# A change to a kernel

A Trainium2 kernel in raw Bass. Each change is traced through the code before it is run; then its result is given, and at the end why.

## The inputs

The reference program's inputs, by name, type and shape:

~~~text
x: float32 [4, 256, 128]
cond_1024: float32 [4, 128]
L0_cond_W_mod: float32 [128, 768]
L0_cond_b_mod: float32 [768]
L0_cond_W_qkv: float32 [128, 3072]
L0_cond_W_out: float32 [1024, 128]
L0_cond_b_out: float32 [128]
L0_cond_W1: float32 [128, 512]
L0_cond_b1: float32 [512]
L0_cond_W2: float32 [512, 128]
L0_cond_b2: float32 [128]
L1_cond_w_norm1: float32 [128]
L1_cond_t1_w1: float32 [128, 128]
L1_cond_t1_b1: float32 [128]
L1_cond_t1_w2: float32 [128, 256]
L1_cond_t1_b2: float32 [256]
L1_cond_w_norm2: float32 [128]
L1_cond_t2_w1: float32 [128, 128]
L1_cond_t2_b1: float32 [128]
L1_cond_t2_w2: float32 [128, 256]
L1_cond_t2_b2: float32 [256]
L1_cond_wq: float32 [128, 128]
L1_cond_bq: float32 [128]
L1_cond_wk: float32 [128, 128]
L1_cond_bk: float32 [128]
L1_cond_wv: float32 [128, 128]
L1_cond_bv: float32 [128]
L1_cond_wo: float32 [128, 128]
L1_cond_bo: float32 [128]
L1_cond_w_gate: float32 [128, 512]
L1_cond_w_up: float32 [128, 512]
L1_cond_w_down: float32 [512, 128]
L2_cond_wi: float32 [128, 128]
L2_cond_ni: float32 [128]
L2_cond_wf: float32 [128, 128]
L2_cond_nf: float32 [128]
L2_cond_wg: float32 [128, 128]
L2_cond_ng: float32 [128]
L2_cond_wo: float32 [128, 128]
L2_cond_no_: float32 [128]
L2_cond_gn: float32 [128]
L2_cond_wm1: float32 [1024, 128]
L2_cond_nm1: float32 [128]
L2_cond_wm2: float32 [128, 512]
L2_cond_nm2: float32 [512]
L2_cond_wa0: float32 [128, 128]
L2_cond_na0: float32 [128]
L2_cond_wa1: float32 [1152, 128]
L2_cond_na1: float32 [128]
L2_cond_wa2: float32 [128, 576]
L2_cond_na2: float32 [576]
L2_cond_wa3: float32 [768, 128]
L2_cond_ba3: float32 [768]
L2_cond_na3: float32 [128]
L2_cond_wr: float32 [768]
L2_cond_wa4: float32 [768, 768]
L2_cond_ba4: float32 [768]
L2_cond_na4: float32 [768]
L3_cond_norm_g: float32 [128]
L3_cond_norm_b: float32 [128]
L3_cond_Wq: float32 [128, 128]
L3_cond_bq: float32 [128]
L3_cond_Wk: float32 [128, 128]
L3_cond_bk: float32 [128]
L3_cond_Wv: float32 [128, 128]
L3_cond_bv: float32 [128]
L3_cond_emb_W: float32 [128, 256]
L3_cond_emb_b: float32 [256]
L3_cond_sn_g: float32 [128]
L3_cond_sn_b: float32 [128]
L3_cond_out_W: float32 [128, 128]
L3_cond_out_b: float32 [128]
~~~

## The kernel

This version passes the check below. Parts that the changes do not touch are left out, as marked.

~~~python
import concourse.bass as bass
import numpy as np
from concourse import mybir
from contextlib import ExitStack
F32 = mybir.dt.float32
BF16 = mybir.dt.bfloat16
F32R = mybir.dt.float32r
ALU = mybir.AluOpType
ACT = mybir.ActivationFunctionType
AX = mybir.AxisListType.X
P = 128
NB, SEQ = 4, 256
QT = SEQ // P
TT_ = NB * QT
TOK = NB * SEQ
H = 16
DH0, DH1 = 64, 8
INNER = H * DH0
FF = 512
ADA = 576
AC = 96
OUT6 = 6 * P
MAGIC = 12582912.0
def columns(sizes):
    at, n = {}, 0
    for name, size in sizes:
        at[name] = (n, n + size)
# ... lines 28 to 32 left out
W2, W2N = columns([("wa0", P), ("wa1", 2 * ADA), ("wa3", OUT6), ("wa4", 6 * OUT6), ("wi", P), ("wf", P),
                   ("wg", P), ("wo", P), ("wm1", 2 * FF), ("wm2", FF)])
W3, W3N = columns([("qkv", 3 * P), ("out", P), ("emb", 2 * P)])
COL, COLN = columns([("c", NB), ("b_mod", 6), ("b1", 4), ("t1b1", 1), ("t1b2", 2), ("t2b1", 1), ("t2b2", 2),
                     ("wn1", 1), ("wn2", 1), ("embb", 2), ("ng", 1), ("nb", 1), ("sng", 1), ("snb", 1), ("bk3", 1)])
ROW, ROWN = columns([("gates", 2 * P), ("b_out", P), ("b2", P), ("bqkv1", 3 * P), ("bo1", P), ("ni", P),
# ... lines 39 to 42 left out
QUANT = [("wa0", P * P), ("wa1", 2 * ADA * P), ("wa2", ADA * P), ("wa3", OUT6 * P), ("wa4", OUT6 * OUT6),
         ("wi", P * P), ("wf", P * P), ("wg", P * P), ("wo", P * P), ("wm1", 2 * FF * P), ("wm2", FF * P)]
QI = {name: n for n, (name, _) in enumerate(QUANT)}
TABLES = [("cos", QT * 2 * DH1), ("sin", QT * 2 * DH1), ("hmask", H), ("ident", P), ("blocks", P),
          ("sel", NB * P), ("inv_n", 11)]
def cond_seq_kernel(nc, x, w0, w1, w2, wa2, w3, col, row, adr, tab, out):
    ctx = ExitStack()
    with ctx:
        sems = {}
        def S(name):
            if name not in sems:
                sems[name] = ctx.enter_context(nc.semaphore(name))
            return sems[name]
        def sb(name, shape, dt=F32):
            return ctx.enter_context(nc.sbuf_tensor(name, shape, dt))
# ... lines 58 to 60 left out
        cols, rows = sb("cols", [P, COLN]), sb("rows", [P, ROWN])
        adrs = sb("adrs", [NB, ADRN])
        TAB, TABN = columns(TABLES)
        tabs = sb("tabs", [P, TABN])
        ident = tabs[:, slice(*TAB["ident"])]
        identb = sb("identb", [P, P], BF16)
        ones = sb("ones", [P, P])
        halves = sb("halves", [P, 8])
        def part(t, at, name, a=0, b=None):
            s, e = at[name]
            return t[:, s + a:(e if b is None else s + b)]
        xs = sb("xs", [P, TT_, P])
        xn = sb("xn", [P, TT_, P])
        tab_ = sb("tab_", [P, 2 * TT_, P])
        ta, tb = tab_[:, 0:TT_, :], tab_[:, TT_:2 * TT_, :]
        xT = sb("xT", [P, TOK])
        big = sb("big", [P, 4 * TOK])
        bns = sb("bns", [P, TT_, 6])
        mv = sb("mv", [P, TT_, 2])
        rstd = sb("rstd", [P, TT_])
# ... lines 81 to 87 left out
        def views(area, *named):
            found, n = [], 0
            for shape in named:
                size = int(np.prod(shape))
                v = area[:, n:n + size]
                if len(shape) > 1:
                    names = "abc"[:len(shape)]
                    v = v.rearrange(f"p ({' '.join(names)}) -> p {' '.join(names)}",
                                    **{k: d for k, d in zip(names, shape)})
                found.append(v)
                n += size
            return found
        nmax = sb("nmax", [P, 2, QT])
        rsum = sb("rsum", [P, 2, QT, 4])
        rrec = sb("rrec", [P, QT, 4])
# ... lines 103 to 110 stand in the diff
        qmx = xn[:, 0, :]
        km = sb("km", [P, NB])
        ks = sb("ks", [P, NB])
        AREA = 14848
        def placed(name, shape, dt=F32):
            return ctx_area.enter_context(nc.sbuf_tensor(name, shape, dt))
# ... lines 117 to 124 left out
        prob1 = tab_[:, 0:12, :].rearrange("p (s q a) d -> p s q (a d)", s=3, q=QT)
        qka = big[:, 2 * TOK:4 * TOK].rearrange("p (i t d) -> p i t d", i=2, t=QT)
        area = sb("area", [P, AREA])
        kTm, qT, vs, prob, pT, att, aT = views(
            area[:, :], (H, SEQ), (8, SEQ), (QT, INNER), (3, QT, SEQ), (2, QT, SEQ), (QT, INNER), (8, SEQ))
# ... lines 130 to 135 stand in the diff
        ctx3 = area[:, 13824:14336].rearrange("p (b d) -> p b d", b=NB)
        w2q = w0s[:, :].bitcast(BF16)[:, 0:W2N]
        wa2q = w0s[0:AC, :].bitcast(BF16)[:, W2N:W2N + 6 * P]
        bank = [ctx.enter_context(nc.psum_tensor(f"bank{i}", [P, 512], F32)) for i in range(8)]
        bankb = [b[:, :].bitcast(BF16) for b in bank]
        block = ctx.enter_context(nc.Block())
        def bview(ap, n, inner):
            return ap.unsqueeze(len(ap.shape)).to_broadcast(list(ap.shape) + [inner])
        def row_bc(r, n):
            return r.unsqueeze(1).to_broadcast([r.shape[0], n, r.shape[1]])
# ... lines 146 to 156 stand in the diff
            if name == "wa2":
                return wa2q[:, ch * P + lo:ch * P + hi]
            width = {"wa0": P, "wa1": 2 * ADA, "wa3": OUT6, "wa4": OUT6}[name]
            return part(w2q, W2, name, ch * width + lo, ch * width + hi)
        def splits(width):
# ... lines 162 to 174 left out
        def masked_key(n):
            r, g, at = 32 * (n % 4), n % H // 4, n // H * SEQ
# ... lines 177 to 201 left out
        def _(pool):
# ... lines 203 to 208 left out
                pool.tensor_tensor(t, t, halves[0:rows_, 0:n], ALU.pow).then_inc(S("rstd"), 1)
# ... lines 210 to 216 left out
            steps = [0]
            def whole_weights(name, lo=0, hi=None):
                j = QI[name]
                r = AC if name == "wa2" else P
                src = wa2s[:, :] if name == "wa2" else part(w2s, W2, name)
                dst = wa2q[:, :] if name == "wa2" else part(w2q, W2, name)
                src, dst = src[:, lo:hi], dst[:, lo:hi]
                pool.tensor_scalar(src, src, wscale[0:r, j:j + 1], MAGIC, ALU.mult, ALU.add).then_inc(S("wq_step"), 1)
                pool.wait_ge(S("wq_step"), steps[0] + 1)
                pool.tensor_scalar(src, src, MAGIC, 1.0, ALU.subtract, ALU.min).then_inc(S("wq_step"), 1)
                pool.wait_ge(S("wq_step"), steps[0] + 2)
                steps[0] += 2
                return pool.tensor_scalar(dst, src, -1.0, None, ALU.max)
            for name in ("wa0", "wa1", "wa2", "wa3"):
                whole_weights(name).then_inc(S("wq"), 1)
            for c, name in enumerate(("wa0", "wa1", "wa2", "wa3", "wr", "wa4")):
                power(name, NB, a4s[:, 2:3], 1)
                w = whole_weights("wa4", c * OUT6, (c + 1) * OUT6)
                if c == 5:
                    w.then_inc(S("wq"), 1)
# ... lines 237 to 243 stand in the diff
            def acti(o, i, f, **kw):
                return nc.scalar.activation(o, i, f, **kw)
            act.wait_ge(S("col_in"), 16)
            acti(silu_c[:, :], part(cols, COL, "c"), ACT.Silu).then_inc(S("silu_c"), 1)
            def modulated(tag, scale, bias):
                for b in range(NB):
                    act.wait_ge(S("normed_T"), 2 * TURNED.index(tag) + b // 2 + 1)
                    acti(xT[:, b * SEQ:(b + 1) * SEQ], bank[6 + b // 2][:, (b % 2) * SEQ:(b % 2 + 1) * SEQ],
                         ACT.Identity, scale=scale(b), bias=bias(b)).then_inc(S("xT"), 1)
# ... lines 253 to 263 left out
            act.sem_inc(S("a0_exp"), 2)
            with act.Fori(0, NB) as b:
                for u in range(4):
                    act.wait_ge(S("a0_qmm"), b * 4 + u + 1)
                    acti(qT[:, 2 * u:2 * u + 2, :], bank[6 + u % 2][:, :], ACT.Copy,
                         scale=float(DH0) ** -0.5).then_inc(S("a0_q"), 1)
# ... lines 270 to 290 left out
            for name, _ in QUANT:
                j = QI[name]
                r = AC if name == "wa2" else P
                src = wa2s[:, :] if name == "wa2" else part(w2s, W2, name)
# ... lines 295 to 298 left out
            for b in range(NB):
                for i, x_ in enumerate((ta, tb)):
# ... lines 301 to 303 left out
                    acti(hi_of(i), x_[:, b * QT:(b + 1) * QT, :].rearrange("p t (h d) -> p (t h) d", d=DH1)
                         .unsqueeze(2).to_broadcast([P, QT * H, 2, DH1]), ACT.Copy).then_inc(S("a1_hi"), 1)
                act.wait_ge(S("a1_qT"), b + 1)
                for c in range(2):
                    acti(qaT[:, 2 * c:2 * c + 2, b * SEQ:(b + 1) * SEQ], bank[4 * (b % 2) + c][:, :],
                         ACT.Copy).then_inc(S("a1_q"), 1)
            act.sem_inc(S("a1_exp"), 2)
            act.wait_ge(S("adr_in"), 16)
            for n in range(NH):
                core_exp(A1, n, n % 3, n % 2, (n // 4) % 2, n % 4, n // 4 if n % 4 == 0 else None)
                if n + H < NH:
                    dst, src = masked_key(n + H)
                    acti(dst, src, ACT.Copy).then_inc(S("a1_kM"), 1)
                if n == WEAVE["wa0"] - 3:
                    acti(a4[:, 0, 0:P], part(adrs, ADR, "c"), ACT.Silu).then_inc(S("silu_row"), 1)
                if n == WEAVE["wa2"] - 1:
                    act.wait_ge(S("ada_y"), 2)
                    acti(a4[:, 0, 0:ADA], a4[:, 2, 0:ADA], ACT.Silu).then_inc(S("silu_row"), 1)
# ... lines 322 to 361 stand in the diff
                acti(fT[:, half * 512:half * 512 + 512], bank[half][:, :], ACT.Identity,
                     bias=part(cols, COL, "bk3")).then_inc(S("l3_k"), 1)
            act.wait_ge(S("l3_kmax"), 1)
            for b in range(NB):
                acti(fT[:, b * SEQ:(b + 1) * SEQ], fT[:, b * SEQ:(b + 1) * SEQ], ACT.Exp, bias=km[:, b:b + 1],
                     accum_out=ks[:, b:b + 1]).then_inc(S("l3_kexp"), 1)
            act.wait_ge(S("l3_qsub"), 1)
            acti(ta[:, :, :], ta[:, :, :], ACT.Exp).then_inc(S("l3_qexp"), 1)
            for half in range(2):
                act.wait_ge(S("l3_kT"), half + 1)
                acti(tb[:, 4 * half:4 * half + 4, :], two(half), ACT.Copy).then_inc(S("l3_kt"), 1)
            for half in range(2):
                act.wait_ge(S("l3_qT"), half + 1)
                acti(xT[:, half * 512:half * 512 + 512], bank[4 + half][:, :], ACT.Copy).then_inc(S("l3_q"), 1)
            for half in range(2):
                act.wait_ge(S("l3_y"), half + 1)
                acti(ta[:, 4 * half:4 * half + 4, :], two(half), ACT.Copy).then_inc(S("l3_ys"), 1)
            for b in range(NB):
                act.wait_ge(S("normed_T"), 2 * TURNED.index("n3y") + b // 2 + 1)
                acti(xT[:, b * SEQ:(b + 1) * SEQ], bank[6 + b // 2][:, (b % 2) * SEQ:(b % 2 + 1) * SEQ],
                     ACT.Silu, scale=emb3[:, 0, b:b + 1], bias=emb3[:, 1, b:b + 1]).then_inc(S("xT"), 1)
        @block.tensor
        def _(pe):
            mm = nc.tensor.matmul
# ... lines 386 to 399 left out
            def transposes(done, src=xn, banks=(6, 7)):
                for t in range(TT_):
                    m = nc.tensor.transpose(bank[banks[t // 4]][:, (t % 4) * P:(t % 4 + 1) * P], src[:, t, :], ident)
                    if t % 4 == 3:
                        m.then_inc(S(done), 1)
# ... lines 405 to 566 left out
            def ada_product(name, pieces):
                n, r, width = ADA_SHAPE[name]
# ... lines 569 to 587 left out
            for i in range(NH + 3):
                if i < NH:
                    g, at = i % H // 4, i // H * SEQ
# ... lines 591 to 604 left out
                    m.then_inc(S("a1_aTmm"), 1)
            for t in range(TT_):
                pe.wait_ge(S("a1_aT"), t // 4 + 1)
                m = mm(bank[t // 4][:, (t % 4) * P:(t % 4 + 1) * P], xT[:, t * P:(t + 1) * P], part(w1s, W1, "wo"),
# ... lines 609 to 616 stand in the diff
                    pe.wait_ge(S("xT"), 3 * NB + 2 * half + 2)
                if u == 6:
                    pe.wait_ge(S("xT"), 4 * NB)
                if u >= 8:
                    pe.wait_ge(S("m1_u"), (u - 8) // 2 + 1)
                m = mm(bank[u % 8][:, :], part(w1s, W1, "up" if up else "gate", j * P, (j + 1) * P),
# ... lines 623 to 690 stand in the diff
                pe.wait_ge(S("xT"), 4 * NB + 2 * half + 2)
                mm(bank[half][:, :], part(w3s, W3, "qkv", 2 * P, 3 * P), xT[:, half * 512:half * 512 + 512],
                   start=True, stop=True).then_inc(S("l3_kmm"), 1)
            for t in range(TT_):
                mm(bank[2 + t // 2][:, (t % 2) * 2 * P:(t % 2 + 1) * 2 * P], xT[:, t * P:(t + 1) * P],
# ... lines 696 to 726 left out
        def _(dve):
            V = nc.vector
            chain = [0]
            def link(ins):
                chain[0] = chain[0] + 1
                ins.then_inc(S("dve_step"), 1)
                dve.wait_ge(S("dve_step"), chain[0])
            def tt(o, a, b, op=ALU.mult):
                return V.tensor_tensor(o, a, b, op)
            def ts(o, a, s1, s2, op0, op1=ALU.bypass):
                return V.tensor_scalar(o, a, s1, s2, op0, op1) if s2 is not None else V.tensor_scalar(o, a, s1, None, op0)
            def by_tile(v):
                return v.unsqueeze(2).to_broadcast([P, v.shape[1], P])
            def layer_norm(tag, src, eps):
                for t in range(TT_):
                    m = V.bn_stats(bns[:, t, :], src[:, t, :])
                link(m)
                for t in range(TT_):
                    m = V.bn_aggr(mv[:, t, :], bns[:, t, :])
                link(m)
                ts(rstd[:, :], mv[:, :, 1], eps, None, ALU.add).then_inc(S("variance"), 1)
                dve.wait_ge(S("rstd"), POWERS.index(tag) + 1)
                for t in range(TT_):
                    m = ts(xn[:, t, :], src[:, t, :], mv[:, t, 0:1], rstd[:, t:t + 1], ALU.subtract, ALU.mult)
                m.then_inc(S("normed"), 1)
                dve.wait_ge(S("normed"), NORMS.index(tag) + 1)
            def rms(tag, src, scratch, width, eps):
                link(tt(scratch, src, src))
# ... lines 755 to 771 stand in the diff
            dve.wait_ge(S("x_in"), 16)
            layer_norm("n0a", xs, 1e-5)
            dve.wait_ge(S("tab_in"), 16)
            V.tensor_copy(identb[:, :], ident).then_inc(S("identb"), 1)
# ... lines 776 to 778 left out
            ts(mod0[:, 1:5:3, :], mod0[:, 1:5:3, :], 1.0, None, ALU.add).then_inc(S("mod0"), 1)
# ... lines 780 to 809 left out
            with dve.Fori(0, NB) as b:
                V.tensor_copy(xTb[:, :], xT[:, bass.ds(b * SEQ, SEQ)]).then_inc(S("a0_xTb"), 1)
                for u in range(4):
                    dve.wait_ge(S("a0_kmm"), b * 4 + u + 1)
                    src = bank[6 + u % 2][:, :].rearrange("p (c k) -> p c k", c=2)
# ... lines 815 to 871 left out
            turned = big[:, TT_ * 2 * P:TT_ * 4 * P].rearrange("p (i t d) -> p i t d", i=2, t=TT_)
# ... lines 873 to 905 left out
            for n in range(H):
                dst, src = masked_key(n)
# ... lines 908 to 944 left out
            def weave(i):
                for name in ADA_NAMES:
                    s = i - WEAVE[name]
                    n, r, width = ADA_SHAPE[name]
# ... lines 949 to 990 left out
            for u in range(8):
                dve.wait_ge(S("m1_mm"), 2 * u + 2)
                dve.wait_ge(S("m1_g"), u + 1)
                j, half = u % 4, u // 4
                o = big[:, j * TOK + half * 512:j * TOK + half * 512 + 512]
                tt(o, o, bank[(2 * u + 1) % 8][:, :]).then_inc(S("m1_u"), 1)
# ... lines 997 to 1093 stand in the diff
                src = bank[2 + t // 2][:, (t % 2) * 2 * P:(t % 2 + 1) * 2 * P]
                tt(ta[:, t, :], src[:, 0:P], part(rows, ROW, "bqv3", 0, P), ALU.add)
                m = tt(big[:, t * P:(t + 1) * P], src[:, P:2 * P], part(rows, ROW, "bqv3", P, 2 * P), ALU.add)
            m.then_inc(S("l3_v"), 1)
            dve.wait_ge(S("l3_k"), 2)
# ... lines 1099 to 1103 left out
            tt(qh, qh, qmx[:, :].unsqueeze(2).to_broadcast([P, TT_ * H, DH1]), ALU.subtract).then_inc(S("l3_qsub"), 1)
# ... lines 1105 to 1107 left out
            tt(qh, qh, qmx[:, :].unsqueeze(2).to_broadcast([P, TT_ * H, DH1])).then_inc(S("l3_qsoft"), 1)
# ... lines 1109 to 1124 left out
def shape_tables():
    at, n = columns(TABLES)
# ... lines 1127 to 1133 left out
    scale = np.float32(DH1) ** np.float32(-0.5)
# ... lines 1135 to 1148 left out
def kernel(**inputs):
# ... lines 1150 to 1160 left out
    wa2 = L(2, "wa2").T.reshape(6, AC, P).transpose(1, 0, 2).reshape(AC, -1)
# ... lines 1162 to 1169 left out
    rows = np.concatenate([bm[2 * P:3 * P], bm[5 * P:], L(0, "b_out"), L(0, "b2"), L(1, "bq"), L(1, "bk"),
# ... lines 1171 to 1183 left out
~~~

## The check

Each version is built for the chip and then run in the instruction-level simulator with its race detector on. The run must end, and the outputs must be finite and agree with the reference within bounds. A version can fail by a data race, a semaphore race, a deadlock, NaN or inf, wrong values, a read of memory that it has not written, or a refusal by the build. The simulator fills memory that was never written with NaN and refuses most reads of bytes that still belong to an earlier tile.

## Change 1, to the kernel above

~~~diff
--- before.py
+++ after.py
@@ -103,8 +103,6 @@
         wsum = sb("wsum", [P, len(QUANT)])
         wclip = sb("wclip", [P, len(QUANT)])
         wscale = sb("wscale", [P, len(QUANT)])
-        am = sb("am", [P, 4, TT_])
-        asc = sb("asc", [P, 4, TT_])
         a4s = sb("a4s", [NB, 8])
         a4q = sb("a4q", [NB, OUT6], BF16)
         a4T = sb("a4T", [P, 6, NB], BF16)
@@ -130,6 +128,12 @@
         par, fT, fTm = views(area[:, :], (NB, OUT6), (TOK,), (TT_, P))
         areab = area[:, :].bitcast(BF16)
         qi, qiT, hq, hqT = views(areab[:, 2 * 9728:], (3, TT_, P), (3, TOK), (QT, FF), (2, 4, P))
+        u3, = views(area[:, 5120:], (2, 3 * 4 * P))
+        u3 = u3.rearrange("p h (j t d) -> p h j t d", j=3, t=4)
+        hidn, = views(area[:, 5120:], (TT_, FF))
+        junk, = views(areab[:, 2 * 9216:], (2, FF))
+        dev2, sq, top2, am2, qs = views(area[:, 14336:], (7, TT_), (7, TT_), (2, 12), (2, 12), (2, 12))
+        top2, am2, qs = (v.rearrange("p h (j t) -> p h j t", j=3) for v in (top2, am2, qs))
         xTb, yb = tb[:, 0:QT, :].rearrange("p a b -> p (a b)"), tb[:, 4:4 + QT, :]
         a4 = big[0:NB, 0:3 * 2 * ADA].rearrange("p (a n) -> p a n", a=3)
         params = adrs[:, 0:OUT6]
@@ -146,11 +150,19 @@
         def two(i, w=512):
             return bank[i][:, :].rearrange("p (t d) -> p t d", d=P)
         ADA_NAMES = ["wa0", "wa1", "wa2", "wa3", "wa4"]
-        POWERS = ["n0a", "n0b", "n1a", "wa0", "wa1", "wa2", "wa3", "wr", "wa4", "n1b", "n2a", "r2a", "o2", "r2o",
-                  "n2b", "r2b", "r2h", "n3", "n3y"]
-        NORMS = ["n0a", "n0b", "n1a", "n1b", "n2a", "n2b", "n3", "n3y"]
+        POWERS = ["n0a", "n0b", "n1a", "wa0", "wa1", "wa2", "wa3", "wr", "wa4", "n1b", "n3", "n3y"]
+        NORMS = ["n0a", "n0b", "n1a", "n1b", "n3", "n3y"]
         TURNED = ["n0a", "n0b", "n1a", "n1b", "n3", "n3y"]
-        QUANTS = ["h2_q", "h2_q", "h2_q", "o2q", "m2q"]
+        DEVIATIONS = {"n2a": (1e-6, P), "h2": (1e-8, P), "oo": (1e-5, P), "o2": (1e-8, P), "n2b": (1e-6, P),
+                      "m2": (1e-8, P), "hh": (1e-8, FF)}
+        SQUARED = [tag for tag in DEVIATIONS if tag[0:2] != "n2"]
+        WHOLE = [("wi", 0), ("wg", 0), ("wf", 0), ("wf", 1), ("wi", 1), ("wg", 1), ("wo", 0), ("wo", 1),
+                 ("wm1", 0), ("wm1", 1)]
+        PLACE = {"wi": 0, "wf": 1, "wg": 2, "wo": 0, "wm1": 0}
+        def half_of(half):
+            return range(4 * half, 4 * half + 4)
+        def nth(tags, tag, half):
+            return 2 * list(tags).index(tag) + half + 1
         ADA_SHAPE = {"wa0": (1, P, P), "wa1": (1, P, 2 * ADA), "wa2": (6, AC, P), "wa3": (1, P, OUT6),
                      "wa4": (6, P, OUT6)}
         def ada_weight(name, ch, lo, hi):
@@ -237,7 +249,25 @@
             for name in ("wi", "wf", "wg", "wo", "wm1", "wm2"):
                 whole_weights(name).then_inc(S("wq"), 1)
             power("n1b", P, rstd[:, :], TT_)
-            for tag in ("n2a", "r2a", "o2", "r2o", "n2b", "r2b", "r2h", "n3", "n3y"):
+            for n, (tag, (eps, width)) in enumerate(DEVIATIONS.items()):
+                for half in range(2):
+                    r = dev2[:, n, 4 * half:4 * half + 4]
+                    if tag in SQUARED:
+                        pool.wait_ge(S("l2_square"), nth(SQUARED, tag, half))
+                        pool.tensor_scalar(r, sq[:, n, 4 * half:4 * half + 4], 1.0 / width, eps, ALU.mult,
+                                           ALU.add).then_inc(S("l2_variance"), 1)
+                    else:
+                        pool.wait_ge(S("l2_stats"), nth(("n2a", "n2b"), tag, half))
+                        pool.tensor_scalar(r, mv[:, 4 * half:4 * half + 4, 1], eps, None, ALU.add
+                                           ).then_inc(S("l2_variance"), 1)
+                    pool.wait_ge(S("l2_variance"), 2 * n + half + 1)
+                    pool.tensor_tensor(r, r, halves[:, 0:4], ALU.pow).then_inc(S("l2_rstd"), 1)
+                if tag == "m2":
+                    for t in range(TT_):
+                        pool.wait_ge(S("m2_h"), t + 1)
+                        pool.tensor_tensor(hidn[:, t, :], big[:, t * FF:(t + 1) * FF], part(rows, ROW, "nm2"),
+                                           ALU.mult).then_inc(S("m2_hn"), 1)
+            for tag in ("n3", "n3y"):
                 power(tag, P, rstd[:, :], TT_)
         @block.scalar
         def _(act):
@@ -322,40 +352,96 @@
             for half in range(2):
                 act.wait_ge(S("a1_aTmm"), half + 1)
                 acti(xT[:, half * 512:half * 512 + 512], bank[6 + half][:, :], ACT.Copy).then_inc(S("a1_aT"), 1)
+            for b in range(NB):
+                act.wait_ge(S("par_mm"), b + 1)
+                for s in range(2):
+                    m = acti(par[:, b, s * 384:(s + 1) * 384], bank[2 + 2 * (b % 2) + s][:, 0:384], ACT.Copy)
+                m.then_inc(S("par"), 1)
             modulated("n1b", lambda b: ada1[:, 2, b:b + 1], lambda b: ada1[:, 3, b:b + 1])
             for u in range(8):
                 act.wait_ge(S("m1_mm"), 2 * u + 1)
                 j, half = u % 4, u // 4
                 acti(big[:, j * TOK + half * 512:j * TOK + half * 512 + 512], bank[(2 * u) % 8][:, :],
                      ACT.Gelu).then_inc(S("m1_g"), 1)
-            def quantised_T(tag, js):
-                for j in js:
-                    act.wait_ge(S("whole_T"), QUANTS.index(tag) + j + 1)
-                    acti(qiT[:, j, :], bankb[j], ACT.Copy).then_inc(S("whole_Ts"), 1)
-            quantised_T("h2_q", range(3))
-            act.wait_ge(S("h2_pre"), 1)
-            acti(tb[:, :, :], tb[:, :, :], ACT.Silu).then_inc(S("h2_silu_i"), 1)
-            act.wait_ge(S("h2_pre"), 3)
-            acti(fTm[:, :, :], fTm[:, :, :], ACT.Silu).then_inc(S("h2_silu_g"), 1)
-            acti(ta[:, :, :], ta[:, :, :], ACT.Sigmoid).then_inc(S("h2_sig"), 1)
+            def squares(tag, half, src):
+                n, count = list(DEVIATIONS).index(tag), nth(SQUARED, tag, half)
+                if count > 2:
+                    act.wait_ge(S("l2_square"), count - 2)
+                for t in half_of(half):
+                    m = acti(junk[:, half, (t % 4) * P:(t % 4 + 1) * P], src(t), ACT.Square,
+                             accum_out=sq[:, n, t:t + 1])
+                m.then_inc(S("l2_square"), 1)
+            def turned(k):
+                name, half = WHOLE[k]
+                act.wait_ge(S("whole_T"), k + 1)
+                acti(qiT[:, PLACE[name], half * 512:half * 512 + 512], bankb[6 + k % 2][:, 0:512],
+                     ACT.Copy).then_inc(S("whole_Ts"), 1)
+            def product(n, dst, f):
+                name, half = WHOLE[n]
+                act.wait_ge(S("h2_mm"), n + 1)
+                for t in half_of(half):
+                    m = acti(dst[:, t, :], two(n)[:, t % 4, :], f, scale=am2[:, half, PLACE[name], t % 4:t % 4 + 1])
+                m.then_inc(S("h2_act"), 1)
+            for half in range(2):
+                act.wait_ge(S("l2_ready"), half + 1)
+                squares("h2", half, lambda t: xn[:, t, :])
+            for k in range(6):
+                name, half = WHOLE[k]
+                if k % 3 == 0:
+                    act.wait_ge(S("l2_scale"), half + 1)
+                for t in range(4):
+                    o = u3[:, half, PLACE[name], t, :]
+                    m = acti(o, o, ACT.Copy, scale=qs[:, half, PLACE[name], t:t + 1])
+                m.then_inc(S("h2_scaled"), 1)
+            for k in range(3):
+                turned(k)
+            product(0, tb, ACT.Silu)
+            product(1, fTm, ACT.Silu)
+            for k in range(3, 6):
+                turned(k)
+            product(2, ta, ACT.Sigmoid)
+            product(3, ta, ACT.Sigmoid)
             for half in range(2):
                 act.wait_ge(S("h2_fT"), half + 1)
-                acti(fT[:, half * 512:half * 512 + 512], bank[half][:, :], ACT.Copy).then_inc(S("h2_fTs"), 1)
+                acti(fT[:, half * 512:half * 512 + 512], bank[2 + half][:, :], ACT.Copy).then_inc(S("h2_fTs"), 1)
+            product(4, tb, ACT.Silu)
+            product(5, fTm, ACT.Silu)
             for half in range(2):
                 act.wait_ge(S("h2_oT"), half + 1)
-                acti(xn[:, 4 * half:4 * half + 4, :], two(4 + half), ACT.Copy).then_inc(S("h2_o"), 1)
-            quantised_T("o2q", [0])
-            quantised_T("m2q", [0])
-            act.wait_ge(S("m2_am"), 1)
-            for t in range(TT_):
-                act.wait_ge(S("m2_mm"), t + 1)
-                acti(big[:, t * FF:(t + 1) * FF], bank[2 * (t % 2) + 2][:, :], ACT.Silu,
-                     scale=am[:, 0, t:t + 1]).then_inc(S("m2_silu"), 1)
-            for t in range(TT_):
-                act.wait_ge(S("m2_hq"), t + 1)
-                acti(hq[:, t % 2, :], big[:, t * FF:(t + 1) * FF], ACT.Copy).then_inc(S("m2_hqs"), 1)
+                squares("oo", half, lambda t: two(6 + half)[:, t % 4, :])
+            for half in range(2):
+                act.wait_ge(S("l2_ready"), 3 + half)
+                squares("o2", half, lambda t: xn[:, t, :])
+            for k in (6, 7):
+                turned(k)
+            for half in range(2):
+                act.wait_ge(S("l2_ready"), 5 + half)
+                squares("m2", half, lambda t: xn[:, t, :])
+            for k in (8, 9):
+                turned(k)
+            def hidden_squares(t):
+                act.wait_ge(S("m2_h"), t + 1)
+                if t >= 2:
+                    act.wait_ge(S("m2_square"), t - 1)
+                m = acti(junk[:, t % 2, :], big[:, t * FF:(t + 1) * FF], ACT.Square,
+                         accum_out=sq[:, 6, t:t + 1])
+                m.then_inc(S("m2_square"), 1)
+                if t % 4 == 3:
+                    act.wait_ge(S("m2_square"), t + 1)
+                    act.sem_inc(S("l2_square"), 1)
+            def hidden_turned(t):
                 act.wait_ge(S("m2_hqT"), t + 1)
                 acti(hqT[:, t % 2, :, :], bankb[t % 2][:, 0:512], ACT.Copy).then_inc(S("m2_hqTs"), 1)
+            act.wait_ge(S("l2_square"), 2 * len(SQUARED) - 2)
+            for t in range(TT_ + 1):
+                if t < TT_:
+                    act.wait_ge(S("m2_mm"), t + 1)
+                    acti(big[:, t * FF:(t + 1) * FF], bank[2 * (t % 2) + 2][:, :], ACT.Silu,
+                         scale=am2[:, t // 4, 0, t % 4:t % 4 + 1]).then_inc(S("m2_silu"), 1)
+                if t >= 1:
+                    hidden_squares(t - 1)
+            for t in range(TT_):
+                hidden_turned(t)
             modulated("n3", lambda b: part(cols, COL, "ng"), lambda b: part(cols, COL, "nb"))
             for half in range(2):
                 act.wait_ge(S("l3_kmm"), half + 1)
@@ -609,8 +695,17 @@
                        start=True, stop=True)
                 if t % 4 == 3:
                     m.then_inc(S("a1_ymm"), 1)
+            pe.wait_ge(S("par_rows"), 1)
+            for b in range(NB):
+                if b >= 2:
+                    pe.wait_ge(S("par"), b - 1)
+                for s in range(2):
+                    m = mm(bank[2 + 2 * (b % 2) + s][:, 0:384], part(tabs, TAB, "sel", b * P, (b + 1) * P)[0:NB, :],
+                           params[:, s * 384:(s + 1) * 384], start=True, stop=True)
+                m.then_inc(S("par_mm"), 1)
             pe.wait_ge(S("normed"), NORMS.index("n1b") + 1)
             transposes("normed_T")
+            pe.wait_ge(S("par"), NB)
             for u in range(16):
                 half, j, up = u // 8, (u % 8) // 2, u % 2
                 if u in (0, 8):
@@ -623,68 +718,72 @@
                        xT[:, half * 512:half * 512 + 512], start=True, stop=True)
                 m.then_inc(S("m1_mm"), 1)
             down("m1_ymm", w1s, W1, "down", lambda half: pe.wait_ge(S("m1_u"), 8))
-            pe.wait_ge(S("par_rows"), 1)
-            for b in range(NB):
-                for s in range(2):
-                    m = mm(bank[2 + 2 * (b % 2) + s][:, 0:384], part(tabs, TAB, "sel", b * P, (b + 1) * P)[0:NB, :],
-                           params[:, s * 384:(s + 1) * 384], start=True, stop=True)
-                m.then_inc(S("par_mm"), 1)
-                if b == 1:
-                    pe.wait_ge(S("par"), 2)
-            def quantised_T(tag, js):
-                for j in js:
-                    pe.wait_ge(S("whole"), QUANTS.index(tag) + j + 1)
-                    for t in range(TT_):
-                        m = nc.tensor.transpose(bankb[j][:, t * P:(t + 1) * P], qi[:, j, t, :], identb[:, :])
-                    m.then_inc(S("whole_T"), 1)
-            pe.wait_ge(S("par"), 4)
-            quantised_T("h2_q", range(3))
-            for n, name in enumerate(("wi", "wf", "wg")):
-                pe.wait_ge(S("whole_Ts"), n + 1)
-                pe.wait_ge(S("wq"), QI[name] + 1)
-                for t in range(TT_):
-                    m = mm(two((3, 5, 0)[n] + t // 4)[:, t % 4, :], qiT[:, n, t * P:(t + 1) * P],
-                           part(w2q, W2, name), start=True, stop=True)
+            def turn_whole(k):
+                name, half = WHOLE[k]
+                pe.wait_ge(S("whole"), k + 1)
+                if k >= 2:
+                    pe.wait_ge(S("whole_Ts"), k - 1)
+                for t in half_of(half):
+                    m = nc.tensor.transpose(bankb[6 + k % 2][:, (t % 4) * P:(t % 4 + 1) * P],
+                                            qi[:, PLACE[name], t, :], identb[:, :])
+                m.then_inc(S("whole_T"), 1)
+            def whole_product(k, to):
+                name, half = WHOLE[k]
+                pe.wait_ge(S("whole_Ts"), k + 1)
+                for t in half_of(half):
+                    m = mm(two(to)[:, t % 4, :], qiT[:, PLACE[name], t * P:(t + 1) * P], part(w2q, W2, name),
+                           start=True, stop=True)
                 m.then_inc(S("h2_mm"), 1)
-            pe.wait_ge(S("h2_sig"), 1)
-            pe.wait_ge(S("h2_pre"), 3)
-            transposes("h2_fT", ta, (0, 1))
-            pe.wait_ge(S("h2_i"), 1)
-            transposes("h2_iT", tb, (2, 3))
-            pe.wait_ge(S("h2_scan"), NB)
-            for t in range(TT_):
-                m = nc.tensor.transpose(two(4 + t // 4)[:, t % 4, :], xT[:, t * P:(t + 1) * P], ident)
-                if t % 4 == 3:
-                    m.then_inc(S("h2_oT"), 1)
-            quantised_T("o2q", [0])
-            pe.wait_ge(S("whole_Ts"), 4)
-            for t in range(TT_):
-                m = mm(two(1 + t // 4)[:, t % 4, :], qiT[:, 0, t * P:(t + 1) * P], part(w2q, W2, "wo"),
-                       start=True, stop=True)
-            m.then_inc(S("o2_mm"), 1)
-            quantised_T("m2q", [0])
-            pe.wait_ge(S("whole_Ts"), 5)
             pe.wait_ge(S("wq"), len(QUANT))
-            for t in range(TT_):
+            for k in range(7):
+                if k < 6:
+                    turn_whole(k)
+                if k >= 1:
+                    whole_product(k - 1, k - 1)
+            def half_T(done, src, half, to):
+                for t in half_of(half):
+                    m = nc.tensor.transpose(two(to)[:, t % 4, :], src(t), ident)
+                m.then_inc(S(done), 1)
+            for half in range(2):
+                pe.wait_ge(S("h2_act"), 3 + half)
+                half_T("h2_fT", lambda t: ta[:, t, :], half, 2 + half)
+            for half in range(2):
+                pe.wait_ge(S("h2_i"), half + 1)
+                half_T("h2_iT", lambda t: tb[:, t, :], half, half)
+                pe.wait_ge(S("h2_scan"), 2 * half + 2)
+                half_T("h2_oT", lambda t: xT[:, t * P:(t + 1) * P], half, 6 + half)
+            for k in (6, 7):
+                turn_whole(k)
+                whole_product(k, k - 6)
+            def hidden_product(t):
+                if t % 4 == 0:
+                    pe.wait_ge(S("whole_Ts"), 9 + t // 4)
                 if t >= 2:
                     pe.wait_ge(S("m2_h"), t - 1)
                 for s in range(2):
                     m = mm(bank[2 * (t % 2) + 2 + s][:, :], qiT[:, 0, t * P:(t + 1) * P],
                            part(w2q, W2, "wm1", s * FF, (s + 1) * FF), start=True, stop=True)
                 m.then_inc(S("m2_mm"), 1)
+            turn_whole(8)
+            turn_whole(9)
             for t in range(TT_):
-                pe.wait_ge(S("m2_hqs"), t + 1)
-                if t >= 2:
-                    pe.wait_ge(S("m2_hqTs"), t - 1)
-                for c in range(4):
-                    m = nc.tensor.transpose(bankb[t % 2][:, c * P:(c + 1) * P], hq[:, t % 2, c * P:(c + 1) * P],
-                                            identb[:, :])
-                m.then_inc(S("m2_hqT"), 1)
-                pe.wait_ge(S("m2_hqTs"), t + 1)
-                for c in range(4):
-                    m = mm(two(6 + t // 4)[:, t % 4, :], hqT[:, t % 2, c, :], part(w2q, W2, "wm2", c * P, (c + 1) * P),
-                           start=(c == 0), stop=(c == 3))
-                m.then_inc(S("m2_ymm"), 1)
+                hidden_product(t)
+            for t in range(TT_ + 1):
+                if t < TT_:
+                    pe.wait_ge(S("m2_hq"), t + 1)
+                    if t >= 2:
+                        pe.wait_ge(S("m2_hqTs"), t - 1)
+                    for c in range(4):
+                        m = nc.tensor.transpose(bankb[t % 2][:, c * P:(c + 1) * P], hq[:, t % 2, c * P:(c + 1) * P],
+                                                identb[:, :])
+                    m.then_inc(S("m2_hqT"), 1)
+                if t >= 1:
+                    r = t - 1
+                    pe.wait_ge(S("m2_hqTs"), r + 1)
+                    for c in range(4):
+                        m = mm(two(6 + r // 4)[:, r % 4, :], hqT[:, r % 2, c, :], part(w2q, W2, "wm2", c * P, (c + 1) * P),
+                               start=(c == 0), stop=(c == 3))
+                    m.then_inc(S("m2_ymm"), 1)
             pe.wait_ge(S("normed"), NORMS.index("n3") + 1)
             transposes("normed_T")
             for half in range(2):
@@ -755,17 +854,6 @@
                 link(V.tensor_reduce(rstd[:, :], scratch, AX, ALU.add))
                 ts(rstd[:, :], rstd[:, :], 1.0 / width, eps, ALU.mult, ALU.add).then_inc(S("variance"), 1)
                 dve.wait_ge(S("rstd"), POWERS.index(tag) + 1)
-            def quantise(src, j, dst, weight):
-                n = src.shape[2]
-                link(V.tensor_reduce(am[:, j, :], src, AX, ALU.max, apply_absolute_value=True))
-                link(ts(am[:, j, :], am[:, j, :], 1e-5, None, ALU.max))
-                link(V.reciprocal(asc[:, j, :], am[:, j, :]))
-                link(ts(asc[:, j, :], asc[:, j, :], 127.0, None, ALU.mult))
-                link(tt(src, src, asc[:, j, :].unsqueeze(2).to_broadcast([P, TT_, n])))
-                link(ts(src, src, MAGIC, MAGIC, ALU.add, ALU.subtract))
-                ts(dst, src, 127.0, -128.0, ALU.min, ALU.max).then_inc(S("whole"), 1)
-                link(ts(am[:, j, :], am[:, j, :], 1.0 / 127.0, wclip[:, QI[weight]:QI[weight] + 1],
-                        ALU.mult, ALU.mult))
             V.memset(wsum[:, :], 0.0).then_inc(S("wsum_zero"), 1)
             dve.wait_ge(S("silu_c"), 1)
             V.tensor_copy(silu_rep[:, :, :], silu_c[:, :].unsqueeze(2).to_broadcast([P, NB, P])).then_inc(S("silu_rep"), 1)
@@ -997,97 +1085,157 @@
             for half in range(2):
                 dve.wait_ge(S("m1_ymm"), half + 1)
                 link(tt(xs[:, 4 * half:4 * half + 4, :], xs[:, 4 * half:4 * half + 4, :], two(half), ALU.add))
-            for b in range(NB):
-                dve.wait_ge(S("par_mm"), b + 1)
-                for s in range(2):
-                    m = V.tensor_copy(par[:, b, s * 384:(s + 1) * 384], bank[2 + 2 * (b % 2) + s][:, 0:384])
-                m.then_inc(S("par"), 1)
-            dve.wait_ge(S("par"), NB)
             def batched(t):
                 return t.rearrange("p (b q) d -> p b q d", q=QT)
-            def par_bc(j):
-                return par[:, :, j * P:(j + 1) * P].unsqueeze(2).to_broadcast([P, NB, QT, P])
-            layer_norm("n2a", xs, 1e-6)
-            link(tt(batched(xn[:, :, :]), batched(xn[:, :, :]), par_bc(1)))
-            link(tt(batched(xn[:, :, :]), batched(xn[:, :, :]), par_bc(0), ALU.add))
-            rms("r2a", xn[:, :, :], ta[:, :, :], P, 1e-8)
-            link(tt(xn[:, :, :], xn[:, :, :], by_tile(rstd[:, :])))
-            for j, (nw, w) in enumerate((("ni", "wi"), ("nf", "wf"), ("ng", "wg"))):
-                link(tt(ta[:, :, :], xn[:, :, :], row_bc(part(rows, ROW, nw), TT_)))
-                quantise(ta[:, :, :], j, qi[:, j, :, :], w)
-            for j, dst in enumerate((tb, ta, fTm)):
-                dve.wait_ge(S("h2_mm"), j + 1)
-                for half in range(2):
-                    m = tt(dst[:, 4 * half:4 * half + 4, :], two((3, 5, 0)[j] + half),
-                           by_tile(am[:, j, 4 * half:4 * half + 4]))
-                m.then_inc(S("h2_pre"), 1)
-            dve.wait_ge(S("h2_silu_i"), 1)
-            dve.wait_ge(S("h2_sig"), 1)
-            V.scalar_tensor_tensor(tb[:, :, :], ta[:, :, :], 1.0, tb[:, :, :], ALU.subtract, ALU.mult,
-                                   reverse0=True).then_inc(S("h2_i"), 1)
-            dve.wait_ge(S("h2_fTs"), 2)
-            for b in range(NB):
-                dve.wait_ge(S("h2_iT"), b // 2 + 1)
-                V.tensor_tensor_scan(xT[:, b * SEQ:(b + 1) * SEQ], fT[:, b * SEQ:(b + 1) * SEQ],
-                                     bank[2 + b // 2][:, (b % 2) * SEQ:(b % 2 + 1) * SEQ], 0.0,
-                                     ALU.mult, ALU.add).then_inc(S("h2_scan"), 1)
-            dve.wait_ge(S("h2_o"), 2)
-            rms("o2", xn[:, :, :], ta[:, :, :], P, 1e-5)
-            link(tt(xn[:, :, :], xn[:, :, :], by_tile(rstd[:, :])))
-            link(tt(xn[:, :, :], xn[:, :, :], row_bc(part(rows, ROW, "gn"), TT_)))
-            dve.wait_ge(S("h2_silu_g"), 1)
-            link(tt(xn[:, :, :], xn[:, :, :], fTm[:, :, :]))
-            rms("r2o", xn[:, :, :], ta[:, :, :], P, 1e-8)
-            link(tt(xn[:, :, :], xn[:, :, :], by_tile(rstd[:, :])))
-            link(tt(xn[:, :, :], xn[:, :, :], row_bc(part(rows, ROW, "no"), TT_)))
-            quantise(xn[:, :, :], 0, qi[:, 0, :, :], "wo")
-            dve.wait_ge(S("o2_mm"), 1)
-            for half in range(2):
-                m = tt(ta[:, 4 * half:4 * half + 4, :], two(1 + half), by_tile(am[:, 0, 4 * half:4 * half + 4]))
-            link(m)
-            link(tt(batched(ta[:, :, :]), batched(ta[:, :, :]), par_bc(2)))
-            link(tt(xs[:, :, :], xs[:, :, :], ta[:, :, :], ALU.add))
-            layer_norm("n2b", xs, 1e-6)
-            link(tt(batched(xn[:, :, :]), batched(xn[:, :, :]), par_bc(4)))
-            link(tt(batched(xn[:, :, :]), batched(xn[:, :, :]), par_bc(3), ALU.add))
-            rms("r2b", xn[:, :, :], ta[:, :, :], P, 1e-8)
-            link(tt(xn[:, :, :], xn[:, :, :], by_tile(rstd[:, :])))
-            link(tt(xn[:, :, :], xn[:, :, :], row_bc(part(rows, ROW, "nm1"), TT_)))
-            quantise(xn[:, :, :], 0, qi[:, 0, :, :], "wm1")
-            dve.sem_inc(S("m2_am"), 1)
-            for t in range(TT_):
-                dve.wait_ge(S("m2_silu"), t + 1)
-                hid = big[:, t * FF:(t + 1) * FF]
-                V.scalar_tensor_tensor(hid, bank[2 * (t % 2) + 3][:, :], am[:, 0, t:t + 1], hid, ALU.mult,
-                                       ALU.mult).then_inc(S("m2_h"), 1)
-            dve.wait_ge(S("m2_h"), TT_)
-            hid = big[:, :].rearrange("p (t d) -> p t d", d=FF)
-            for t in range(TT_):
-                m = tt(xT[:, (t % 2) * FF:(t % 2 + 1) * FF], hid[:, t, :], hid[:, t, :])
-                link(m)
-                m = V.tensor_reduce(rstd[:, t:t + 1], xT[:, (t % 2) * FF:(t % 2 + 1) * FF], AX, ALU.add)
-            link(m)
-            ts(rstd[:, :], rstd[:, :], 1.0 / FF, 1e-8, ALU.mult, ALU.add).then_inc(S("variance"), 1)
-            dve.wait_ge(S("rstd"), POWERS.index("r2h") + 1)
-            for t in range(TT_):
-                m = V.scalar_tensor_tensor(hid[:, t, :], hid[:, t, :], rstd[:, t:t + 1], part(rows, ROW, "nm2"),
-                                           ALU.mult, ALU.mult)
-            link(m)
-            link(V.tensor_reduce(am[:, 1, :], hid, AX, ALU.max, apply_absolute_value=True))
-            link(ts(am[:, 1, :], am[:, 1, :], 1e-5, None, ALU.max))
-            link(V.reciprocal(asc[:, 1, :], am[:, 1, :]))
-            link(ts(asc[:, 1, :], asc[:, 1, :], 127.0, None, ALU.mult))
-            link(ts(am[:, 1, :], am[:, 1, :], 1.0 / 127.0, wclip[:, QI["wm2"]:QI["wm2"] + 1], ALU.mult, ALU.mult))
-            for t in range(TT_):
-                link(ts(hid[:, t, :], hid[:, t, :], asc[:, 1, t:t + 1], MAGIC, ALU.mult, ALU.add))
-                link(ts(hid[:, t, :], hid[:, t, :], MAGIC, 127.0, ALU.subtract, ALU.min))
-                ts(hid[:, t, :], hid[:, t, :], -128.0, None, ALU.max).then_inc(S("m2_hq"), 1)
-            dve.wait_ge(S("m2_ymm"), TT_)
-            for half in range(2):
-                m = tt(ta[:, 4 * half:4 * half + 4, :], two(6 + half), by_tile(am[:, 1, 4 * half:4 * half + 4]))
-            link(m)
-            link(tt(batched(ta[:, :, :]), batched(ta[:, :, :]), par_bc(5)))
-            link(tt(xs[:, :, :], xs[:, :, :], ta[:, :, :], ALU.add))
+            def mark(ins):
+                chain[0] += 1
+                ins.then_inc(S("dve_step"), 1)
+                return chain[0]
+            def after(step):
+                dve.wait_ge(S("dve_step"), step)
+            def dev(tag, t=None):
+                n = list(DEVIATIONS).index(tag)
+                return dev2[:, n, t:t + 1]
+            def wait_dev(tag, half):
+                dve.wait_ge(S("l2_rstd"), nth(DEVIATIONS, tag, half))
+            def stats(half):
+                for t in half_of(half):
+                    m = V.bn_stats(bns[:, t, :], xs[:, t, :])
+                after(mark(m))
+                for t in half_of(half):
+                    m = V.bn_aggr(mv[:, t, :], bns[:, t, :])
+                m.then_inc(S("l2_stats"), 1)
+            def par_of(t, j):
+                return par[:, t // QT, j * P:(j + 1) * P]
+            def centred(tag, half, j):
+                dve.wait_ge(S("l2_stats"), nth(("n2a", "n2b"), tag, half))
+                for t in half_of(half):
+                    m = V.scalar_tensor_tensor(xn[:, t, :], xs[:, t, :], mv[:, t, 0:1], par_of(t, j), ALU.subtract, ALU.mult)
+                return mark(m)
+            def shifted(tag, half, j, step):
+                wait_dev(tag, half)
+                after(step)
+                for t in half_of(half):
+                    m = V.scalar_tensor_tensor(xn[:, t, :], xn[:, t, :], dev(tag, t), par_of(t, j), ALU.mult, ALU.add)
+                m.then_inc(S("l2_ready"), 1)
+            def largest(ready, half, names, norms):
+                dve.wait_ge(S("l2_ready"), ready)
+                for name, nw in zip(names, norms):
+                    m = tt(u3[:, half, PLACE[name]], xn[:, 4 * half:4 * half + 4, :], row_bc(part(rows, ROW, nw), 4))
+                after(mark(m))
+                n = len(names)
+                return mark(V.tensor_reduce(top2[:, half, 0:n, :].rearrange("p j t -> p (j t)"),
+                                            u3[:, half, 0:n].rearrange("p j t d -> p (j t) d"), AX, ALU.max,
+                                            apply_absolute_value=True))
+            def worths(tag, half, at, n, weight, step):
+                wait_dev(tag, half)
+                after(step)
+                r = dev2[:, list(DEVIATIONS).index(tag), 4 * half:4 * half + 4].unsqueeze(1).to_broadcast([P, n, 4])
+                a, q = am2[:, half, at:at + n, :], qs[:, half, at:at + n, :]
+                link(tt(a, top2[:, half, at:at + n, :], r))
+                link(ts(a, a, 1e-5, None, ALU.max))
+                link(V.reciprocal(q, a))
+                link(V.scalar_tensor_tensor(q, q, 127.0, r, ALU.mult, ALU.mult))
+                V.scalar_tensor_tensor(a, a, 1.0 / 127.0, wclip[:, QI[weight]:QI[weight] + n].unsqueeze(2)
+                                       .to_broadcast([P, n, 4]), ALU.mult, ALU.mult).then_inc(S("l2_scale"), 1)
+            def rounded(k):
+                name, half = WHOLE[k]
+                o = u3[:, half, PLACE[name]]
+                after(mark(ts(o, o, 127.0, -128.0, ALU.min, ALU.max)))
+                ts(qi[:, PLACE[name], 4 * half:4 * half + 4, :], o, MAGIC, MAGIC, ALU.add, ALU.subtract
+                   ).then_inc(S("whole"), 1)
+            def residual(half, src, at, j, ready, n):
+                dve.wait_ge(S(ready), n)
+                for t in half_of(half):
+                    m = V.scalar_tensor_tensor(ta[:, t, :], src[:, t % 4, :], am2[:, half, at, t % 4:t % 4 + 1],
+                                               par_of(t, j), ALU.mult, ALU.mult)
+                after(mark(m))
+                h4 = slice(4 * half, 4 * half + 4)
+                return mark(tt(xs[:, h4, :], xs[:, h4, :], ta[:, h4, :], ALU.add))
+            dve.wait_ge(S("par"), NB)
+            for half in range(2):
+                stats(half)
+            steps = [centred("n2a", half, 1) for half in range(2)]
+            for half in range(2):
+                shifted("n2a", half, 0, steps[half])
+            steps = [largest(1 + half, half, ("wi", "wf", "wg"), ("ni", "nf", "ng")) for half in range(2)]
+            for half in range(2):
+                worths("h2", half, 0, 3, "wi", steps[half])
+            for k in range(6):
+                dve.wait_ge(S("h2_scaled"), k + 1)
+                rounded(k)
+            def gated(half):
+                dve.wait_ge(S("h2_act"), (2, 6)[half])
+                h4 = slice(4 * half, 4 * half + 4)
+                return mark(tt(fTm[:, h4, :], fTm[:, h4, :], row_bc(part(rows, ROW, "gn"), 4)))
+            gates_ = [gated(0)]
+            for half in range(2):
+                dve.wait_ge(S("h2_act"), (4, 5)[half])
+                h4 = slice(4 * half, 4 * half + 4)
+                V.scalar_tensor_tensor(tb[:, h4, :], ta[:, h4, :], 1.0, tb[:, h4, :], ALU.subtract, ALU.mult,
+                                       reverse0=True).then_inc(S("h2_i"), 1)
+                dve.wait_ge(S("h2_fTs"), half + 1)
+                dve.wait_ge(S("h2_iT"), half + 1)
+                for b in (2 * half, 2 * half + 1):
+                    V.tensor_tensor_scan(xT[:, b * SEQ:(b + 1) * SEQ], fT[:, b * SEQ:(b + 1) * SEQ],
+                                         bank[half][:, (b % 2) * SEQ:(b % 2 + 1) * SEQ], 0.0,
+                                         ALU.mult, ALU.add).then_inc(S("h2_scan"), 1)
+            gates_.append(gated(1))
+            steps = []
+            for half in range(2):
+                wait_dev("oo", half)
+                after(gates_[half])
+                for t in half_of(half):
+                    m = V.scalar_tensor_tensor(xn[:, t, :], two(6 + half)[:, t % 4, :], dev("oo", t), fTm[:, t, :],
+                                               ALU.mult, ALU.mult)
+                m.then_inc(S("l2_ready"), 1)
+                steps.append(largest(3 + half, half, ("wo",), ("no",)))
+            def spread(half, n):
+                dve.wait_ge(S("l2_scale"), n)
+                o = u3[:, half, 0]
+                after(mark(tt(o, o, by_tile(qs[:, half, 0, :]))))
+            for half in range(2):
+                worths("o2", half, 0, 1, "wo", steps[half])
+                spread(half, 3 + half)
+                rounded(6 + half)
+            steps = []
+            for half in range(2):
+                after(residual(half, two(half), 0, 2, "h2_mm", 7 + half))
+                stats(half)
+                steps.append(centred("n2b", half, 4))
+            for half in range(2):
+                shifted("n2b", half, 3, steps[half])
+            steps = [largest(5 + half, half, ("wm1",), ("nm1",)) for half in range(2)]
+            for half in range(2):
+                worths("m2", half, 0, 1, "wm1", steps[half])
+                spread(half, 5 + half)
+                rounded(8 + half)
+            dve.wait_ge(S("l2_scale"), 6)
+            for t in range(TT_ + 2):
+                if t < TT_:
+                    dve.wait_ge(S("m2_silu"), t + 1)
+                    hid = big[:, t * FF:(t + 1) * FF]
+                    V.scalar_tensor_tensor(hid, bank[2 * (t % 2) + 3][:, :], am2[:, t // 4, 0, t % 4:t % 4 + 1], hid,
+                                           ALU.mult, ALU.mult).then_inc(S("m2_h"), 1)
+                if t >= 2:
+                    r = t - 2
+                    dve.wait_ge(S("m2_hn"), r + 1)
+                    m = V.tensor_reduce(top2[:, r // 4, 1, r % 4:r % 4 + 1], hidn[:, r, :], AX, ALU.max,
+                                        apply_absolute_value=True)
+            last = mark(m)
+            for half in range(2):
+                worths("hh", half, 1, 1, "wm2", last)
+                dve.wait_ge(S("l2_scale"), 7 + half)
+                for t in half_of(half):
+                    o = hidn[:, t, :]
+                    after(mark(ts(o, o, qs[:, half, 1, t % 4:t % 4 + 1], 127.0, ALU.mult, ALU.min)))
+                    after(mark(ts(o, o, -128.0, MAGIC, ALU.max, ALU.add)))
+                    if t >= 2:
+                        dve.wait_ge(S("m2_hqT"), t - 1)
+                    ts(hq[:, t % 2, :], o, MAGIC, None, ALU.subtract).then_inc(S("m2_hq"), 1)
+            for half in range(2):
+                m = residual(half, two(6 + half), 1, 5, "m2_ymm", 4 * half + 4)
+            after(m)
             layer_norm("n3", xs, 1e-5)
             for t in range(TT_):
                 dve.wait_ge(S("l3_qv"), t // 2 * 2 + 2)
~~~

### Trace

1. Hunks in order.
 - Buffers: `am`, `asc` removed. New views of `area`: `u3`, `hidn`, `junk`, `dev2`, `sq`, `top2`, `am2`, `qs`.
 - Tables: `POWERS` and `NORMS` lose the layer 2 tags. `DEVIATIONS`, `SQUARED`, `WHOLE`, `PLACE`, `nth` are new.
 - Pool: a deviation loop (`l2_variance`, `l2_rstd`) and the `hidn` product (`m2_hn`).
 - ACT: copies `par` earlier (banks 2-5), does squares (`l2_square`), scaling (`h2_scaled`), half-wise copies (`whole_Ts`), products with activation (`h2_act`), and the hidden layer.
 - PE: `par_mm` moved before the n1b transposes; layer 2 by halves.
 - DVE: `quantise` removed; layer 2 rewritten with `mark`/`after`.

2. Layout, in fp32 words of `area`. `par` 0-3072, `fT` to 4096, `fTm` to 5120. `u3` is 2·1536, so 5120-8192. `hidn` is 8·512, so 5120-9216. `junk` is 1024 bf16, so 9216-9728. `qi` 9728-11264, `qiT` to 12800, `hq` to 13312, `hqT` to 13824, `ctx3` to 14336. The small views take 56+56+24·3=184, ending at 14520 of 14848. Only `u3` and `hidn` overlap. Space shrinks elsewhere.

3. `u3` against `hidn`: can Pool write `hidn` while `u3` is live? Pool waits `m2_h` t+1, incremented by a DVE instruction queued after `rounded(9)`, the last reader of `u3`; DVE is strict FIFO by the Trainium skill's TensorE page. The earlier ACT writes of `u3` are behind `h2_scaled` 6. Closed.

4. `par` moved early. PE writes banks 2..5 after `a1_ymm`'s products in banks 0 and 1. b=0 takes banks 2,3; b=1 takes 4,5; b=2 waits `par`≥1; b=3 waits `par`≥2. ACT copies after `par_mm` b+1. The u loop, which uses all banks, has `pe.wait_ge(S("par"), NB)`. Is anything still reading banks 2-5? The attention's evacuations precede `a1_aTmm`/`a1_aT`, and ada evacuations precede `par_rows`; the line that increments `par_rows` is left out. It stands ahead of the old use, in DVE code before the layer 2 hunk. A cycle would need it behind `m1_mm`; the printed m1 loop shows no such increment. Writing `par` over words 0-3072 comes after `a1_aTmm`, hence after the attention products. The views that layer 1 lays there are left out, but PE finishes its matmuls in program order.

5. Counters of the shared power path. `POWERS` now ends n1b, n3, n3y, matching Pool's calls. The rewritten layer 2 code no longer increments `variance`, `rstd` or `normed`. `NORMS.index("n3")+1`=5, and the norms run are n0a, n0b, n1a, n1b, n3. They agree.

6. `l2_square`: SQUARED is h2, oo, o2, m2, hh, counts 1..10. `squares` gives 1..8. `hidden_squares` uses `act.sem_inc(S("l2_square"), 1)`, a sequencer instruction. Could it pass an earlier engine increment? `act.wait_ge(S("l2_square"), 2 * len(SQUARED) - 2)` =8 comes first, and `m2_square`≥t+1 precedes each `sem_inc`. Values 9 and 10 follow t=3 and t=7; Pool waits 9 and 10. The `junk` reuse waits count-2, or `m2_square` t-1. Closed.

7. Other counts. `l2_ready`: n2a 1,2; oo 3,4; n2b 5,6; the waits 1+half, 3+half, 5+half agree. `l2_stats` 1..4. `l2_scale`: h2 1,2; o2 3,4; m2 5,6; hh 7,8; waits half+1, 3+half, 5+half, 6, 7+half. `l2_rstd` 14 in DEVIATIONS order, which is the order DVE needs: n2a, h2, oo, o2, n2b, m2, hh. `whole` k+1 from `rounded(k)` in order 0..9.

8. PE and ACT interleave for k=0..6. PE: turn 0; turn 1, product 0 (needs `whole_Ts` 1); turn 2 (needs 1), product 1; turn 3 (needs 2); and so on, ending with product 5 (`whole_Ts` 6). ACT: turned 0-2, products 0,1, turned 3-5, products 2,3. Turned 3 needs `whole_T` 4, which PE issues after product 1 and before product 2. No cycle. Bank k holds WHOLE[k]: wi0, wg0, wf0, wf1, wi1, wg1; ACT maps 0→tb, 1→fTm, 2,3→ta, 4→tb, 5→fTm. Right tensors and halves.

9. Recurrence. PE puts `ta` halves into banks 2,3 after `h2_act` 3,4, so ACT has read them. DVE half 0 waits `h2_act` 4 and writes `tb`; PE transposes into bank 0 (read by product 0 already); the scan writes `xT`; PE waits `h2_scan` 2 and fills bank 6, last read by turned(4), covered by `whole_Ts` 6. Half 1: `h2_act` 5, bank 1, `h2_scan` 4, bank 7. ACT copies `fT` before product 4, and that copy needs only `h2_act` 3,4. No cycle.

10. Output norm. ACT reads bank 6+half for squares; DVE reads the same bank only after `wait_dev("oo", half)`, which follows those squares. No bank shared at once. `xn` is overwritten there: ACT's h2 squares precede its oo squares. Later `centred("n2b")` overwrites `xn` after `worths("o2", …)` waited for the o2 squares of both halves. Closed.

11. turn 6,7 rewrite banks 6,7 after `whole` 7,8, which follow both DVE reads. Products 6,7 go to banks 0,1, read by scans before. `residual` waits `h2_mm` 7+half and uses `am2[:, half, 0]`, rewritten for wo only after `gated(1)` saw `h2_act` 6, so ACT's scale reads are over.

12. Hidden layer. t=0: banks 2,3 after `whole_Ts` 9; t=4 waits 10; t≥2 waits `m2_h` t-1. ACT at t=1: silu(1), then squares(0) on `m2_h` 1. t=8: squares(7) only. DVE at t=2 reduces r=0 after `m2_hn` 1. Pool does its eight products after m2's deviations and before hh; hh needs `l2_square` 9, supplied without anything that Pool has queued behind that wait. No cycle. `am2` slot 0 feeds silu, slot 1 the `hh` stage.

13. `hq` slots: DVE waits `m2_hqT` t-1 from t=2. `hqT` slot t%2: ACT waits `m2_hqT` t+1; PE queued transpose t after product t-2, and MATMULs complete in program order (the Trainium skill, TensorE). Banks 0,1 reuse waits `m2_hqTs` t-1. ACT reaches `hidden_turned` after all squares, which do not need PE's second loop. Sums in banks 6,7 run one group at a time.

14. Values. q=127·r/max(top·r,1e-5), a=max·wclip/127; clip before rounding gives the same integers. Centred·par1, then ·rstd+par0, equals the old order of norm, scale, shift. For hh, max|h·nm2|·r and q·hidn agree. `wclip` columns 5,6,7 match PLACE wi, wf, wg.

15. DVE dependencies: each in-place pair has `link` or `after`: `centred`→`shifted` by step, u3→reduce, top2→`worths`, ta→xs, xs→`stats`. `fTm` is covered by `gates_`. `V.reciprocal(q, a)` is linked before `a` is rewritten.

16. Operands. Pool's new code touches only SBUF (`sq`, `mv`, `dev2`, `halves`, `rows`, `big`, `hidn`). DVE has at most one PSUM tensor per instruction. `ACT.Copy` with a `[P,1]` scale is new here; the Trainium skill gives scale as immediate or pointer and lists no exception for Copy. The bf16 `junk` has an fp32 accumulator `sq`, so no low-precision sum is stored.

17. Weighing: no fault followed. The riskiest new access is the early `par_mm` into banks 2-5 and `par` into `area`; `pe.wait_ge(S("par_rows"), 1)`, the `a1_aT` waits and `act.wait_ge(S("par_mm"), b + 1)` close it on the printed lines. Left over are uses of `am`/`asc` or of `area` in lines left out, and the builder's view of the new operands. The forecast is a pass.

Verdict before the run: it passes the check (chance of passing: 83 in 100).

### Result

The version passed the check.

## Why change 1 passed

A near version deadlocked:

~~~text
DeadlockException: Deadlock detected!
simulate(): machine quiescent with 18 timeline(s) still parked — deadlock:
  core 0 I-224: parked on SemWait { wait: SyncWait { sync_type: semaphore, id: 126, ant_name: Some("m2_h"), wait_mode: sem_ge_imm, wait_value: Some(1), wait_reg: None }, receive_overhead_ns: 35 }
  core 0 I-2947: parked on SemWait { wait: SyncWait { sync_type: semaphore, id: 226, ant_name: Some("whole"), wait_mode: sem_ge_imm, wait_value: Some(10), wait_reg: None }, receive_overhead_ns: 12 }
[cut]
~~~

From that version to this one:

~~~diff
--- before.py
+++ after.py
@@ -263,9 +263,9 @@
                     pool.wait_ge(S("l2_variance"), 2 * n + half + 1)
                     pool.tensor_tensor(r, r, halves[:, 0:4], ALU.pow).then_inc(S("l2_rstd"), 1)
-                    if tag == "m2":
-                        for t in half_of(half):
-                            pool.wait_ge(S("m2_h"), t + 1)
-                            pool.tensor_tensor(hidn[:, t, :], big[:, t * FF:(t + 1) * FF], part(rows, ROW, "nm2"),
-                                               ALU.mult).then_inc(S("m2_hn"), 1)
+                if tag == "m2":
+                    for t in range(TT_):
+                        pool.wait_ge(S("m2_h"), t + 1)
+                        pool.tensor_tensor(hidn[:, t, :], big[:, t * FF:(t + 1) * FF], part(rows, ROW, "nm2"),
+                                           ALU.mult).then_inc(S("m2_hn"), 1)
             for tag in ("n3", "n3y"):
                 power(tag, P, rstd[:, :], TT_)
~~~

Pool's new loop holds both the layer 2 deviations and the `hidn` products, so Pool's queue order could close a cycle. DVE's `worths("m2", 1, …)` runs `wait_dev("m2", half)`, which asks `l2_rstd` for 2·5+1+1 = 12. It stands before `rounded(9)` and before the loop that increments `m2_h`. Pool must therefore produce the 12th `l2_rstd` before its first wait on `m2_h`.

The passing code does this: `if tag == "m2":` sits outside `for half in range(2):`, so both pow steps are issued first.

In the near version the block stood inside the half loop. After `l2_rstd` 11, Pool met `pool.wait_ge(S("m2_h"), t + 1)` with t=0. The message shows a wait on `m2_h` ≥ 1. It names no engine, but Pool is the likely one: PE and ACT come to that value only after `turn_whole(9)` and `turned(9)`. The wait on `whole` ≥ 10 fits `turn_whole(9)` on PE, starved of `rounded(9)`. DVE's likely wait, `l2_rstd` ≥ 12, is in the cut part.

The rule comes from the code: the increment that a wait needs must not depend on anything queued behind that wait. The moved lines are the whole difference between the two versions.

The trace in hindsight. The forecast was right. Step 12 decided it: "Pool does its eight products after m2's deviations and before hh". That is the order the near version broke, though the step did not spell out that DVE's `worths("m2", 1, …)` needs `l2_rstd` 12 before any `m2_h`. Step 17 ranked the early `par_mm` as riskiest, while the near version failed at the Pool loop. 

Step 4 rested partly on left-out lines, the `par_rows` increment and the earlier uses of banks 2-5. The pass settles that doubt for the simulator, along with leftover uses of `am` or `asc` and the builder's acceptance of a `[P,1]` scale with `ACT.Copy`. Behaviour on a chip is not run.

To carry over. When work is split into halves and one engine's loop both feeds a second engine and waits on it, check that every increment the second engine needs before its first reply is queued ahead of the first engine's wait for that reply, for the last half as well as the first.
